# A change to a kernel

A Trainium2 kernel in Tile. Each change is traced through the code before it is run; then its result is given, and at the end why.

## The inputs

The reference program's inputs, by name, type and shape:

~~~text
L0_attn_a_hidden_states: float32 [2, 512, 512]
L0_attn_a_q_codes: int32 [512, 4096]
L0_attn_a_q_scales: float32 [4, 4096]
L0_attn_a_k_codes: int32 [512, 1024]
L0_attn_a_k_scales: float32 [4, 1024]
L0_attn_a_v_codes: int32 [512, 1024]
L0_attn_a_v_scales: float32 [4, 1024]
L0_attn_a_o_codes: int32 [4096, 512]
L0_attn_a_o_scales: float32 [32, 512]
L0_attn_b_Wq: float32 [512, 512]
L0_attn_b_Wk: float32 [512, 128]
L0_attn_b_Wv: float32 [512, 128]
L0_attn_b_Wo: float32 [512, 512]
L0_ffn_gate_w: float32 [8, 512]
L0_ffn_lora_A: float32 [8, 64, 512]
L0_ffn_lora_B: float32 [8, 512, 64]
~~~

## The kernel

This version passes the check below.

~~~python
from contextlib import ExitStack
import numpy as np
import concourse.bass as bass
import concourse.tile as tile
from concourse import mybir
from concourse.bass import ts
from concourse.masks import make_causal_mask, make_identity
from concourse._compat import with_exitstack
F32 = mybir.dt.float32
I32 = mybir.dt.int32
F32R = mybir.dt.float32r
AF = mybir.ActivationFunctionType
ALU = mybir.AluOpType
AX = mybir.AxisListType
PSUM = bass.MemoryType.PSUM
P = 128
B, S, DM = 2, 512, 512
NT = S // P
NC = DM // P
A_NH, A_NKV, A_HD = 32, 8, 128
A_G = A_NH // A_NKV
U = 512
B_NH, B_NKV, B_HD = 32, 8, 16
B_G = B_NH // B_NKV
STRIP = 32
NE, RANK = 8, 64
EPS = 1e-5
MASK = -1e30
@with_exitstack
def kernel_body(
    ctx: ExitStack,
    tc: tile.TileContext,
    x_in: bass.AP,
    q_codes: bass.AP,
    q_scales: bass.AP,
    k_codes: bass.AP,
    k_scales: bass.AP,
    v_codes: bass.AP,
    v_scales: bass.AP,
    o_codes: bass.AP,
    o_scales: bass.AP,
    wq_b: bass.AP,
    wkv_b: bass.AP,
    wo_b: bass.AP,
    gate_w: bass.AP,
    lora_a: bass.AP,
    lora_b: bass.AP,
    rope_a: bass.AP,
    rope_b: bass.AP,
    out: bass.AP,
):
    nc = tc.nc
    const = ctx.enter_context(tc.tile_pool(name="const", bufs=1))
    big = ctx.enter_context(tc.tile_pool(name="big", bufs=2))
    small = ctx.enter_context(tc.tile_pool(name="small", bufs=4))
    x = {}
    def load_x(which, b, pool, tag):
        xb = pool.tile([P, NT, DM], F32, tag=tag, name=f"x_{which}_{b}")
        for t in range(NT):
            nc.sync.dma_start(xb[:, t, :], x_in[b, ts(t, P), :])
            x[b, t] = xb[:, t, :]
    ident = const.tile([P, P], F32, tag="ident", name="ident")
    make_identity(nc, ident)
    mask = const.tile([P, P], F32, tag="mask", name="mask")
    make_causal_mask(nc, mask, MASK)
    tri = const.tile([P, S], F32, tag="tri", name="tri")
    nc.gpsimd.memset(tri[:, : S - P], 0.0)
    nc.gpsimd.tensor_copy(tri[:, S - P :], mask)
    eps = const.tile([P, 1], F32, tag="eps", name="eps")
    nc.gpsimd.memset(eps, EPS)
    root = const.tile([P, 1], F32, tag="root", name="root")
    nc.scalar.activation(root, eps, AF.Sqrt)
    order = const.tile([P, NE], F32, tag="order", name="order")
    for e in range(NE):
        nc.gpsimd.memset(order[:, e : e + 1], float(NE - e))
    def norm_transposed(b, which, pool, tag, take=None):
        var = small.tile([P, NT, 2], F32, tag="mv", name=f"mv_{which}_{b}")
        for t in range(NT):
            st = small.tile([P, 6], F32, tag="st", name=f"st_{which}_{b}_{t}")
            nc.vector.bn_stats(st, x[b, t])
            nc.vector.bn_aggr(var[:, t, :], st)
        std = small.tile([P, NT], F32, tag="std", name=f"std_{which}_{b}")
        nc.scalar.activation(std, var[:, :, 1], AF.Sqrt, bias=eps)
        rstd = small.tile([P, NT], F32, tag="rstd", name=f"rstd_{which}_{b}")
        nc.vector.reciprocal(rstd, std)
        xT = None if take else xtp.tile([P, NC, S], F32, tag="xnT", name=f"xnT_{which}_{b}")
        for t in range(NT):
            xn = x[b, t] if take else lnp.tile([P, DM], F32, tag="xn", name=f"xn_{which}_{b}_{t}")
            nc.vector.tensor_scalar(
                xn, x[b, t], var[:, t, 0:1], rstd[:, t : t + 1], ALU.subtract, ALU.mult
            )
            pt = pool.tile([P, NC, P], F32, tag=tag, name=f"pxT_{which}_{b}_{t}")
            for c in range(NC):
                nc.tensor.transpose(pt[:, c, :], xn[:, ts(c, P)], ident)
            if take:
                take(t, pt)
            else:
                nc.scalar.copy(xT[:, :, ts(t, P)], pt)
        return xT
    homes, banks, lora = {}, [], {}
    def place(kind, shape, name):
        if kind == "bank":
            pool, tag = banks[0]
            banks.append(banks.pop(0))
        else:
            pool, tag = homes[kind]
        return pool.tile(shape, F32, tag=tag, name=name)
    gw = const.tile([P, NC, STRIP], F32, tag="gw", name="gw")
    nc.gpsimd.memset(gw, 0.0)
    fold = const.tile([P, NE], F32, tag="fold", name="fold")
    nc.vector.tensor_reduce(
        fold, ident.rearrange("p (c e) -> p e c", e=STRIP)[:, :NE, :], AX.X, ALU.add
    )
    gate = ctx.enter_context(tc.tile_pool(name="gate", bufs=1))
    def load_lora(pool, tags):
        for k, src in (("a", lora_a), ("b", lora_b)):
            if k in tags:
                lora[k] = pool.tile([P, NC, DM], F32, tag=tags[k], name=f"lora_{k}")
                nc.sync.dma_start(lora[k], src.rearrange("(c p) n -> p c n", p=P))
    def halves(src, hi, lo):
        nc.scalar.copy(hi, src)
        nc.vector.tensor_tensor(lo, src, hi.bitcast(F32), ALU.subtract)
    MM = 0.9
    def norm_parts(b, which):
        var = small.tile([P, NT, 2], F32, tag="mv", name=f"mv_{which}_{b}")
        for t in range(NT):
            st = small.tile([P, 6], F32, tag="st", name=f"st_{which}_{b}_{t}")
            nc.vector.bn_stats(st, x[b, t])
            nc.vector.bn_aggr(var[:, t, :], st)
        std = small.tile([P, NT], F32, tag="std", name=f"std_{which}_{b}")
        nc.scalar.activation(std, var[:, :, 1], AF.Sqrt, bias=eps)
        rstd = small.tile([P, NT], F32, tag="rstd", name=f"rstd_{which}_{b}")
        nc.vector.reciprocal(rstd, std)
        yield 7.0
        xT = place("xT", [P, NC, S], f"xnT_{which}_{b}")
        for t in range(NT):
            xn = place("xn", [P, DM], f"xn_{which}_{b}_{t}")
            nc.vector.tensor_scalar(
                xn, x[b, t], var[:, t, 0:1], rstd[:, t : t + 1], ALU.subtract, ALU.mult
            )
            pt = place("bank", [P, NC, P], f"pxT_{which}_{b}_{t}")
            for c in range(NC):
                nc.tensor.transpose(pt[:, c, :], xn[:, ts(c, P)], ident)
            nc.scalar.copy(xT[:, :, ts(t, P)], pt)
            yield MM
        return xT
    def experts(b, which, store):
        xT = yield from norm_parts(b, which)
        nm = f"{which}_{b}"
        def st(tag, n=1):
            return gate.tile([P, NT, n], F32, tag=tag, name=f"{tag}_{nm}")
        def each(a):
            return a.to_broadcast([P, NT, NE])
        pg = place("bank", [P, S], f"pg_{nm}")
        for c in range(NC):
            nc.tensor.matmul(pg[ts(c, STRIP)], gw[:, c, :], xT[:, c, :], start=True, stop=True)
        shares = place("xn", [P, S], f"shares_{nm}")
        nc.scalar.copy(shares, pg)
        yield MM
        hT = place("hT", [P, NC, S], f"hT_{nm}")
        def ranks(er):
            ph = place("bank", [P, S], f"ph_{nm}_{er}")
            for c in range(NC):
                nc.tensor.matmul(
                    ph, lora["a"][:, c, ts(er, P)], xT[:, c, :], start=(c == 0), stop=(c == NC - 1)
                )
                if c == NC - 1:
                    nc.scalar.copy(hT[:, er, :], ph)
                yield MM
        yield from ranks(0)
        lg = place("bank", [P, NT, NE], f"lg_{nm}")
        for t in range(NT):
            nc.tensor.matmul(lg[:, t, :], shares[:, ts(t, P)], fold, start=True, stop=True)
        mx, pr, den, rden = st("gmx"), st("gp", NE), st("gden"), st("grden")
        nc.vector.tensor_reduce(mx, lg, AX.X, ALU.max)
        nc.vector.tensor_tensor(pr, lg, each(mx), ALU.subtract)
        nc.scalar.activation(pr, pr, AF.Exp)
        nc.vector.tensor_reduce(den, pr, AX.X, ALU.add)
        nc.vector.reciprocal(rden, den)
        nc.vector.tensor_tensor(pr, pr, each(rden), ALU.mult)
        yield MM
        best, hot = [], []
        left = pr
        for n in range(2):
            m, key, km, oh = st(f"m{n}"), st(f"key{n}", NE), st(f"km{n}"), st(f"oh{n}", NE)
            nc.vector.tensor_reduce(m, left, AX.X, ALU.max)
            nc.vector.tensor_tensor(key, left, each(m), ALU.is_equal)
            nc.vector.tensor_tensor(
                key, key, order.unsqueeze(1).to_broadcast([P, NT, NE]), ALU.mult
            )
            nc.vector.tensor_reduce(km, key, AX.X, ALU.max)
            nc.vector.tensor_tensor(oh, key, each(km), ALU.is_equal)
            best.append(m)
            hot.append(oh)
            if n == 0:
                left = st("left", NE)
                nc.vector.scalar_tensor_tensor(left, oh, -2.0, pr, ALU.mult, ALU.add)
        tot, rtot, w = st("tot"), st("rtot"), st("gw", NE)
        nc.vector.tensor_tensor(tot, best[0], best[1], ALU.add)
        nc.vector.reciprocal(rtot, tot)
        nc.vector.tensor_tensor(w, hot[0], hot[1], ALU.add)
        nc.vector.tensor_tensor(w, w, pr, ALU.mult)
        nc.vector.tensor_tensor(w, w, each(rtot), ALU.mult)
        for er in range(1, NC):
            yield from ranks(er)
        for t in range(NT):
            we = place("we", [P, NE, RANK], f"we_{nm}_{t}")
            nc.gpsimd.tensor_copy(we, w[:, t, :].unsqueeze(2).to_broadcast([P, NE, RANK]))
            wef = we.rearrange("p e r -> p (e r)")
            tp = place("bank", [P, NC, P], f"wT_{nm}_{t}")
            for er in range(NC):
                nc.tensor.transpose(tp[:, er, :], wef[:, ts(er, P)], ident)
            part = hT[:, :, ts(t, P)]
            nc.vector.tensor_tensor(part, part, tp, ALU.mult)
            yield MM
        for t in range(NT):
            py = place("bank", [P, DM], f"py_{nm}_{t}")
            for c in range(NC):
                nc.tensor.matmul(
                    py, hT[:, c, ts(t, P)], lora["b"][:, c, :], start=(c == 0), stop=(c == NC - 1)
                )
                if c == NC - 1:
                    nc.vector.tensor_tensor(x[b, t], x[b, t], py, ALU.add)
                    if store:
                        nc.sync.dma_start(out[b, ts(t, P), :], x[b, t])
                yield MM
    with ExitStack() as actx:
        xp = actx.enter_context(tc.tile_pool(name="xa", bufs=1))
        kvp = actx.enter_context(tc.tile_pool(name="kv", bufs=4))
        tabs = actx.enter_context(tc.tile_pool(name="tabs", bufs=1))
        rp = actx.enter_context(tc.tile_pool(name="rope", bufs=2))
        qtp = actx.enter_context(tc.tile_pool(name="qT", bufs=4))
        pp = actx.enter_context(tc.tile_pool(name="p", bufs=2))
        ptp = actx.enter_context(tc.tile_pool(name="pT", bufs=2))
        atp = actx.enter_context(tc.tile_pool(name="attnT", bufs=2))
        accp = actx.enter_context(tc.tile_pool(name="acc", bufs=1))
        wkvp = actx.enter_context(tc.tile_pool(name="wkv", bufs=2))
        wpool = actx.enter_context(tc.tile_pool(name="w", bufs=4))
        ps_tp = actx.enter_context(tc.tile_pool(name="ps_tp", bufs=2, space=PSUM))
        ps_o = actx.enter_context(tc.tile_pool(name="ps_o", bufs=2, space=PSUM))
        ps_mm = actx.enter_context(tc.tile_pool(name="ps_mm", bufs=2, space=PSUM))
        ps_sc = actx.enter_context(tc.tile_pool(name="ps_sc", bufs=2, space=PSUM))
        def own_scales(scales, rows, what):
            sc = rp.tile([P, P], F32, tag="own", name=f"rows_{what}")
            nc.sync.dma_start(sc[:rows], scales.rearrange("u (r d) -> (u r) d", d=P))
            tp = ps_o.tile([P, P], F32, tag="o", name=f"ps_s_{what}")
            nc.tensor.transpose(tp[:, :rows], sc[:rows], ident[:rows, :rows])
            own = tabs.tile([P, P], F32, tag=f"s{what}", name=f"s_{what}")
            nc.vector.tensor_copy(own[:, :rows], tp[:, :rows])
            return own
        def whole(codes, u, what, pool=wpool, gpsimd=False):
            cd = big.tile([P, NC * U], I32, tag="big", name=f"codes_{what}_{u}")
            nc.sync.dma_start(cd, codes[u])
            w = pool.tile([P, NC, U], F32R, tag="w", name=f"w_{what}_{u}")
            wf = w.rearrange("p c n -> p (c n)")
            if gpsimd:
                nc.gpsimd.tensor_scalar(wf, cd, -8.0, 1.0, ALU.add, ALU.mult)
            else:
                nc.scalar.activation(wf, cd, AF.Copy, bias=-8.0)
            return w
        wkv, xh, xl, own = {}, {}, {}, {}
        load_x("a", 0, ptp, "pT")
        own["k"] = own_scales(k_scales, 2 * 4 * NC, "k")
        wkv["k"] = whole(k_codes, 0, "k", wkvp, gpsimd=True)
        own["q"] = own_scales(q_scales, 8 * 4 * NC, "q")
        wq = {0: whole(q_codes, 0, "q")}
        load_x("a", 1, ptp, "pT")
        def two_parts(b):
            xh[b] = xp.tile([P, NC, S], F32R, tag=f"xh{b}", name=f"xh_{b}")
            xl[b] = xp.tile([P, NC, S], F32R, tag=f"xl{b}", name=f"xl_{b}")
            norm_transposed(
                b, "a", ps_tp, "tp",
                lambda t, pt: halves(pt, xh[b][:, :, ts(t, P)], xl[b][:, :, ts(t, P)]),
            )
        two_parts(0)
        tab = tabs.tile([P, 2, S], F32, tag="tab", name="tab")
        nc.sync.dma_start(tab, rope_a)
        own["v"] = own_scales(v_scales, 2 * 4 * NC, "v")
        wkv["v"] = whole(v_codes, 0, "v", wkvp, gpsimd=True)
        two_parts(1)
        so = own_scales(o_scales, A_NH * NC, "o")
        acc = {b: accp.tile([P, NC, S], F32, tag=f"acc{b}", name=f"acc_{b}") for b in range(B)}
        def projected(kind, w, u, h, b, nm):
            r = rp.tile([P, S], F32, tag=f"r{kind}", name=f"r_{nm}")
            for c in range(NC):
                ps = ps_mm.tile([P, S], F32, tag="mm", name=f"ps_{nm}_{c}")
                nc.tensor.matmul(ps, w[:, c, ts(h, A_HD)], xh[b][:, c, :], start=True, stop=False)
                nc.tensor.matmul(ps, w[:, c, ts(h, A_HD)], xl[b][:, c, :], start=False, stop=True)
                n = (u * NC + c) * 4 + h
                s = own[kind][:, n : n + 1]
                if c == 0:
                    nc.scalar.activation(r, ps, AF.Copy, scale=s)
                else:
                    nc.vector.scalar_tensor_tensor(r, ps, s, r, ALU.mult, ALU.add)
                yield
            return r
        def rotated(dst, kind, w, u, h, b, nm):
            r = yield from projected(kind, w, u, h, b, nm)
            rs = rp.tile([P, S], F32, tag=f"rs{kind}", name=f"rs_{nm}")
            nc.vector.tensor_tensor(rs[0:64], r[64:128], tab[64:128, 1, :], ALU.mult)
            nc.vector.tensor_tensor(rs[64:128], r[0:64], tab[0:64, 1, :], ALU.mult)
            nc.gpsimd.tensor_tensor(r, r, tab[:, 0, :], ALU.mult)
            nc.gpsimd.tensor_tensor(dst, r, rs, ALU.add)
            yield
        def values_of(dst, w, u, h, b, nm):
            r = yield from projected("v", w, u, h, b, nm)
            tp = ps_tp.tile([P, NT, P], F32, tag="tp", name=f"tp_{nm}")
            for t in range(NT):
                nc.tensor.transpose(tp[:, t, :], r[:, ts(t, P)], ident)
            nc.scalar.copy(dst, tp)
            yield
        def softmaxed(prs, qT, kT, nm):
            for i in range(NT):
                n = (i + 1) * P
                if i % 2 == 0:
                    den = small.tile([P, 2], F32, tag="den", name=f"den_{nm}_{i}")
                sc = ps_sc.tile([P, S], F32, tag="sc", name=f"sc_{nm}_{i}")
                nc.tensor.matmul(sc[:, :n], qT[:, ts(i, P)], kT[:, :n], start=True, stop=True)
                nmx = small.tile([P, 1], F32, tag="nmx", name=f"nmx_{nm}_{i}")
                nc.vector.tensor_tensor_reduce(
                    sc[:, :n], sc[:, :n], tri[:, S - n :], -(A_HD**-0.5), 3e38,
                    ALU.add, ALU.min, nmx,
                )
                pr = pp.tile([P, n], F32, tag=f"p{i}", name=f"p_{nm}_{i}")
                nc.scalar.activation(
                    pr, sc[:, :n], AF.Exp, bias=nmx, scale=-1.0,
                    accum_out=den[:, i % 2 : i % 2 + 1],
                )
                prs.append(pr)
                if i % 2:
                    rden = small.tile([P, 2], F32, tag="rden", name=f"rden_{nm}_{i}")
                    nc.vector.reciprocal(rden, den)
                    for j in (i - 1, i):
                        nc.gpsimd.tensor_scalar(
                            prs[j], prs[j], rden[:, j % 2 : j % 2 + 1], 1.0, ALU.mult, ALU.mult
                        )
                yield
        def weighted(ah, al, prs, v, nm):
            pT = ptp.tile([P, NT, S], F32, tag="pT", name=f"pT_{nm}")
            for i in range(NT):
                tp = ps_tp.tile([P, NT, P], F32, tag="tp", name=f"tp_{nm}_{i}")
                for j in range(i + 1):
                    nc.tensor.transpose(tp[:, j, :], prs[i][:, ts(j, P)], ident)
                nc.scalar.copy(pT[:, 0 : i + 1, ts(i, P)], tp[:, 0 : i + 1, :])
                yield
            av = ps_tp.tile([P, S], F32, tag="tp", name=f"av_{nm}")
            for j in range(NT):
                nc.tensor.matmul(
                    av[:, j * P :], v[:, j, :], pT[:, j, j * P :], start=(j == 0), stop=(j == NT - 1)
                )
            halves(av, ah, al)
            yield
        def output(w, h, head, b, ah, al, nm):
            for n in range(NC):
                ps = ps_o.tile([P, S], F32, tag="o", name=f"ps_o_{nm}_{n}")
                nc.tensor.matmul(ps, w[:, h, ts(n, P)], ah, start=True, stop=False)
                nc.tensor.matmul(ps, w[:, h, ts(n, P)], al, start=False, stop=True)
                s, to = so[:, head * NC + n : head * NC + n + 1], acc[b][:, n, :]
                if head == 0:
                    nc.scalar.activation(to, ps, AF.Copy, scale=s)
                elif n == 0:
                    part = rp.tile([P, S], F32, tag="part", name=f"part_{nm}")
                    nc.scalar.activation(part, ps, AF.Copy, scale=s)
                    nc.gpsimd.tensor_tensor(to, to, part, ALU.add)
                else:
                    nc.vector.scalar_tensor_tensor(to, ps, s, to, ALU.mult, ALU.add)
                yield
        def in_turn(*stages):
            stages = list(stages)
            while stages:
                stages = [st for st in stages if next(st, stages) is not stages]
        def added(b):
            for t in range(NT):
                tp = place("bank", [P, NC, P], f"px_{b}_{t}")
                for n in range(NC):
                    nc.tensor.transpose(tp[:, n, :], acc[b][:, n, ts(t, P)], ident)
                nc.vector.tensor_tensor(
                    x[b, t], x[b, t], tp.rearrange("p n f -> p (n f)"), ALU.add
                )
                yield
        def paired(stage):
            for _ in range(4):
                next(stage, None)
                next(stage, None)
                yield
        kTs, vs = {}, {}
        def keys_values(g):
            u, h = divmod(g, 4)
            if g == 4:
                wkv["k"] = whole(k_codes, u, "k", wkvp)
                wkv["v"] = whole(v_codes, u, "v", wkvp)
            for b in range(B):
                kTs[g, b] = kvp.tile([P, S], F32, tag="kT", name=f"kT_{g}_{b}")
                vs[g, b] = kvp.tile([P, NT, P], F32, tag="v", name=f"v_{g}_{b}")
                yield from rotated(kTs[g, b], "k", wkv["k"], u, h, b, f"k_{g}_{b}")
                yield from values_of(vs[g, b], wkv["v"], u, h, b, f"v_{g}_{b}")
        def chain(*stages):
            for stage in stages:
                yield from stage
        def some(stage, n):
            for _ in range(n):
                next(stage, None)
                yield
        more = keys_values(0)
        in_turn(some(more, 5))
        units = [(g, b, h) for g in range(A_NKV) for b in range(B) for h in range(A_G)]
        wo, qTs, prs, ats = {}, {}, {}, {}
        for n in range(len(units) + 4):
            turn = []
            def at(lag):
                if 0 <= n - lag < len(units):
                    g, b, h = units[n - lag]
                    return (g, b, h, f"{g}_{b}_{h}")
            if at(3):
                g, b, h, nm = at(3)
                ats[g, b, h] = [
                    atp.tile([P, S], F32R, tag=f"a{k}", name=f"a{k}_{nm}") for k in "hl"
                ]
                turn.append(weighted(*ats[g, b, h], prs.pop((g, b, h)), vs[g, b], nm))
            if at(0):
                g, b, h, nm = at(0)
                if (b, h) == (0, 0):
                    if g:
                        wq[g] = whole(q_codes, g, "q")
                    wo[g] = whole(o_codes, g, "o")
                    after = keys_values(g + 1) if g + 1 < A_NKV else iter(())
                    more = chain(more, after)
                qTs[g, b, h] = qtp.tile([P, S], F32, tag="qT", name=f"qT_{nm}")
                turn.append(rotated(qTs[g, b, h], "q", wq[g], g, h, b, f"q_{nm}"))
            if at(4):
                g, b, h, nm = at(4)
                turn.append(output(wo[g], h, g * A_G + h, b, *ats.pop((g, b, h)), nm))
            if at(2):
                g, b, h, nm = at(2)
                prs[g, b, h] = []
                turn.append(softmaxed(prs[g, b, h], qTs.pop((g, b, h)), kTs[g, b], nm))
            turn.append(some(more, 3 + (units[min(n, 63)][0] == 0)))
            if n == 60:
                nc.sync.dma_start(gw[:, :, :NE], gate_w)
                load_lora(wkvp, {"a": "w", "b": "w"})
                for b in range(B):
                    load_x("r", b, big, "big")
                homes.update(xT=(wpool, "w"), hT=(wpool, "w"), xn=(rp, "rq"), we=(rp, "rsq"))
                banks[:] = [(ps_mm, "mm"), (ps_sc, "sc")]
                early = chain(added(0), experts(0, "f1", False))
            if n >= 64:
                turn.append(paired(early))
            in_turn(*turn)
        in_turn(added(1), early)
    xtp = ctx.enter_context(tc.tile_pool(name="xnT", bufs=2))
    w2 = ctx.enter_context(tc.tile_pool(name="w2", bufs=1))
    load_lora(w2, {"a": "la"})
    wq2 = w2.tile([P, NC, DM], F32, tag="wq2", name="wq2")
    nc.sync.dma_start(wq2, wq_b.rearrange("(c p) n -> p c n", p=P))
    wkv2 = w2.tile([P, NC, 256], F32, tag="wkv2", name="wkv2")
    nc.sync.dma_start(wkv2, wkv_b.rearrange("(c p) n -> p c n", p=P))
    tabb = w2.tile([P, NT, 4, B_HD], F32, tag="tabb", name="tabb")
    nc.sync.dma_start(tabb, rope_b)
    load_lora(w2, {"b": "lb"})
    wo2 = w2.tile([P, NC, DM], F32, tag="wo2", name="wo2")
    for sp in range(4):
        for par in range(2):
            at = sp * STRIP + par * B_HD
            for kh in range(2):
                nc.sync.dma_start(
                    wo2[at : at + B_HD, 2 * kh : 2 * kh + 2, :],
                    wo_b.rearrange("(k s g r d) n -> k s r d g n", k=2, s=4, g=2, r=2)[kh, sp, par],
                )
    HALF = P // 2
    NQ = 4
    qs = [w2.tile([P, 2, S], F32, tag=f"qs{n}", name=f"qs_{n}") for n in range(NQ)]
    ks = [w2.tile([P, 4, S], F32, tag=f"ks{n}", name=f"ks_{n}") for n in range(2)]
    vpads = [
        w2.tile([P, NT, 2, 4, STRIP], F32, tag=f"vpad{n}", name=f"vpad_{n}") for n in range(B)
    ]
    for pad in (*ks, *qs, *vpads):
        nc.gpsimd.memset(pad, 0.0)
    for pad in ks:
        for sp in range(4):
            at = (1 - sp % 2) * HALF
            nc.gpsimd.memset(pad[at : at + 2, sp, :], -1.0)
    for pad in vpads:
        for t in range(NT):
            for kh in range(2):
                nc.gpsimd.memset(pad[:, t, kh, :, B_HD : B_HD + 1], 1.0)
    temps = ctx.enter_context(tc.tile_pool(name="temps", bufs=4))
    wep = ctx.enter_context(tc.tile_pool(name="we", bufs=2))
    bp = ctx.enter_context(tc.tile_pool(name="b", bufs=1))
    hp = ctx.enter_context(tc.tile_pool(name="hT", bufs=1))
    hlp = ctx.enter_context(tc.tile_pool(name="hl", bufs=2))
    ptp = ctx.enter_context(tc.tile_pool(name="pT2", bufs=6))
    ps_x = ctx.enter_context(tc.tile_pool(name="ps_x", bufs=5, space=PSUM))
    ps_n = ctx.enter_context(tc.tile_pool(name="ps_n", bufs=1, space=PSUM))
    ps_f = ctx.enter_context(tc.tile_pool(name="ps_f", bufs=2, space=PSUM))
    homes.update(xT=(xtp, "xnT"), xn=(temps, "t"), hT=(hp, "hT"), we=(wep, "we"))
    ALONE, BESIDE = [(ps_x, "x")], [(ps_f, "f")]
    banks[:] = ALONE
    def rope_heads(ps, nh, t, first, nm):
        hd = B_HD // 2
        src = ps.rearrange("p (h d) -> p h d", d=B_HD)
        rc = temps.tile([P, B_NH, B_HD], F32, tag="t", name=f"rc_{nm}")
        rs = temps.tile([P, B_NH, B_HD], F32, tag="t", name=f"rs_{nm}")
        cos, sin = tabb[:, t, first : first + 1, :], tabb[:, t, first + 1 : first + 2, :]
        nc.vector.tensor_tensor(rc[:, :nh], src, cos.to_broadcast([P, nh, B_HD]), ALU.mult)
        for to, of in ((0, hd), (hd, 0)):
            nc.vector.tensor_tensor(
                rs[:, :nh, to : to + hd],
                src[:, :, of : of + hd],
                sin[:, :, to : to + hd].to_broadcast([P, nh, hd]),
                ALU.mult,
            )
        nc.gpsimd.tensor_tensor(rc[:, :nh], rc[:, :nh], rs[:, :nh], ALU.add)
        return rc.rearrange("p h d -> p (h d)")
    qTs, khls = {}, {}
    def projections(b):
        xT = yield from norm_parts(b, "b")
        v = vpads[b]
        khl = khls[b] = bp.tile([P, 2, S], F32R, tag="khl", name=f"khl_{b}")
        def keys_turned(t, rk):
            tp = place("bank", [P, P], f"tpk_{b}_{t}")
            nc.tensor.transpose(tp, rk[:, :P], ident)
            halves(tp, khl[:, 0, ts(t, P)], khl[:, 1, ts(t, P)])
        old = None
        for t in range(NT):
            nm = f"b_{b}_{t}"
            pkv = place("bank", [P, DM], f"pkv_{nm}")
            for c in range(NC):
                nc.tensor.matmul(
                    pkv[:, :256], xT[:, c, ts(t, P)], wkv2[:, c, :], start=(c == 0), stop=(c == NC - 1)
                )
                if c == 1:
                    yield MM
            rk = rope_heads(pkv[:, 0:128], B_NKV, t, 0, f"k{nm}")
            for kh in range(2):
                nc.scalar.copy(
                    v[:, t, kh, :, :B_HD],
                    pkv[:, 128 + kh * 64 : 192 + kh * 64].rearrange("p (s d) -> p s d", d=B_HD),
                )
            if old:
                keys_turned(*old)
            old = t, rk
            yield MM
        qT = qTs[b] = bp.tile([P, NC, S], F32, tag=f"qT{b}", name=f"qT_{b}")
        def queries_turned(t, rq):
            tp = place("bank", [P, NC, P], f"tpq_{b}_{t}")
            for c in range(NC):
                nc.tensor.transpose(tp[:, c, :], rq[:, ts(c, P)], ident)
            nc.scalar.copy(qT[:, :, ts(t, P)], tp)
        for t in range(NT):
            nm = f"b_{b}_{t}"
            pq = place("bank", [P, DM], f"pq_{nm}")
            for c in range(NC):
                nc.tensor.matmul(
                    pq, xT[:, c, ts(t, P)], wq2[:, c, :], start=(c == 0), stop=(c == NC - 1)
                )
                if c == 0 and t == 0:
                    keys_turned(*old)
                if c == NC - 1:
                    rq = rope_heads(pq, B_NH, t, 2, f"q{nm}")
                yield MM
            if t:
                queries_turned(*old)
                yield 0.5
            old = t, rq
        yield 3 * MM
        queries_turned(*old)
    pairs = [
        (b, kh, g, pr) for b in range(B) for kh in range(2) for g in range(B_G) for pr in range(2)
    ]
    STEPS, LEAD, HELD = 3, 6, 1
    hls, mms, nums, oNs, pTs = {}, {}, {}, {}, {}
    dens = {}
    def keys_in(b, kh):
        for sp in range(4):
            for n in range(4):
                at, of = (sp % 2) * HALF + n * B_HD, (kh * 4 + sp) * B_HD
                nc.sync.dma_start(
                    ks[kh][at : at + B_HD, sp, :], khls[b][of : of + B_HD, n // 2, :].bitcast(F32)
                )
    def queries_halved(p):
        b, kh, g, _ = pairs[p]
        hl = hlp.tile([P, 2, S], F32R, tag="hl", name=f"hl_{p}")
        halves(qTs[b][:, kh * 2 + g // 2, :], hl[:, 0, :], hl[:, 1, :])
        for n in range(4):
            hls[p + n] = hl
    def queries_in(p):
        _, _, g, pr = pairs[p]
        hl = hls.pop(p)
        for h in range(2):
            of = ((g % 2) * 4 + pr * 2 + h) * B_HD
            for n in range(4):
                at = h * HALF + n * B_HD
                nc.sync.dma_start(
                    qs[p % NQ][at : at + B_HD, h, :], hl[of : of + B_HD, n % 2, :].bitcast(F32)
                )
    def maxima():
        for p, (b, kh, g, pr) in enumerate(pairs):
            q, k = qs[p % NQ].bitcast(F32R), ks[kh].bitcast(F32R)
            top = small.tile([P, NT, 2], F32, tag="top", name=f"top_{p}")
            for tiles in ((0, 1), (3,), (2,)):
                sc = [
                    ps_x.tile([P, S], F32, tag="x", name=f"sc_b_{p}_{tiles[0]}_{h}")
                    for h in range(2)
                ]
                parts, at = [], 0
                for i in tiles:
                    n = (i + 1) * P
                    parts += [(i, n, h, sc[h][:, at : at + n]) for h in range(2)]
                    at += n
                for i, n, h, part in parts:
                    rows = ts(h, HALF)
                    nc.tensor.matmul(
                        part, q[rows, h, ts(i, P)], k[rows, pr * 2 + h, :n], start=True, stop=True
                    )
                for i, n, h, part in parts:
                    nc.vector.tensor_tensor_reduce(
                        part, part, tri[:, S - n :], 1.0, -3e38, ALU.add, ALU.max,
                        top[:, i, h : h + 1],
                    )
                if tiles == (2,):
                    mm = mms[p] = small.tile([P, NT, 2, 2], F32R, tag="mm", name=f"mm_{p}")
                    nc.vector.tensor_copy(mm[:, :, :, 0], top)
                    nc.vector.tensor_tensor(
                        mm[:, :, :, 1], top, mm[:, :, :, 0].bitcast(F32), ALU.subtract
                    )
                yield
    def maxima_in(p):
        mm = mms.pop(p).bitcast(F32).rearrange("p t h n -> p t (h n)")
        tp = ps_f.tile([P, S], F32, tag="f", name=f"tpm_{p}")
        for t in range(NT):
            nc.tensor.transpose(tp[:4, ts(t, P)], mm[:, t, :], ident)
        rows = temps.tile([P, S], F32, tag="t", name=f"mrow_{p}")
        nc.scalar.copy(rows[:4], tp[:4])
        for h in range(2):
            at = (1 - h) * HALF
            nc.sync.dma_start(qs[p % NQ][at : at + 2, h, :], rows[2 * h : 2 * h + 2, :])
    due = []
    def probabilities():
        for p, (b, kh, g, pr) in enumerate(pairs):
            q, k = qs[p % NQ].bitcast(F32R), ks[kh].bitcast(F32R)
            for tiles in ((0,), (1,), (3, 2)):
                wide = sum(S - j * P for j in tiles)
                for h in range(2):
                    sp = pr * 2 + h
                    st = ps_x.tile([P, S], F32, tag="x", name=f"st_b_{p}_{tiles[0]}_{h}")
                    pT = ptp.tile(
                        [P, wide], F32, tag=f"pT{wide}", name=f"pT_b_{p}_{tiles[0]}_{h}",
                        bufs=6 if wide == S else 10,
                    )
                    at = 0
                    for j in tiles:
                        n = S - j * P
                        nc.tensor.matmul(
                            st[:, at : at + n], k[:, sp, ts(j, P)], q[:, h, j * P :],
                            start=True, stop=True,
                        )
                        pTs[b, kh, g, j, sp] = pT[:, at : at + n]
                        at += n
                    nc.scalar.activation(pT, st[:, :wide], AF.Exp)
                    diag = pT[:, : len(tiles) * P].rearrange("p (m n) -> p m n", n=P)
                    nc.gpsimd.affine_select(
                        diag, diag, [[0, len(tiles)], [1, P]], ALU.is_ge, 0.0,
                        base=0, channel_multiplier=-1,
                    )
                if pr == 1:
                    for j in sorted(tiles):
                        pT4 = [pTs.pop((b, kh, g, j, n)) for n in range(4)]
                        due.append(lambda a=(b, kh, g, j, pT4): weighted_b(*a))
                yield
    def weighted_b(b, kh, g, j, pT):
        first, last = j == 0, j == NT - 1
        if first:
            nums[b, kh, g] = ps_n.tile([P, S], F32, tag="num", name=f"num_b_{b}_{kh}_{g}")
        for sp in range(4):
            nc.tensor.matmul(
                nums[b, kh, g][ts(sp, STRIP), j * P :], vpads[b][:, j, kh, sp, :], pT[sp],
                start=first, stop=last,
            )
        if not last:
            return
        c, par = kh * 2 + g // 2, g % 2
        if par == 0:
            got = oNs[b, c] = bp.tile([P, S], F32, tag="oN", name=f"oN_b_{b}_{c}", bufs=6)
        else:
            got = temps.tile([P, S], F32, tag="t", name=f"o1_b_{b}_{c}")
        nc.scalar.copy(got, nums.pop((b, kh, g)))
        if par == 0:
            dens[b, c] = bp.tile([P, S], F32, tag=f"dens{c % 2}", name=f"dens_b_{b}_{c}")
            nc.gpsimd.memset(dens[b, c], 1.0)
        for sp in range(4):
            at = sp * STRIP
            nc.sync.dma_start(
                dens[b, c][at + par : at + par + 1, :], got[at + B_HD : at + B_HD + 1, :]
            )
        if par == 1:
            for sp in range(4):
                at = sp * STRIP
                nc.sync.dma_start(oNs[b, c][at + B_HD : at + STRIP, :], got[at : at + B_HD, :])
            quotients.append(divided(b, c))
    quotients = []
    def divided(b, c):
        for _ in range(2):
            yield MM
        rden = temps.tile([P, S], F32, tag="t", name=f"rden_b_{b}_{c}")
        for n in range(2):
            part = ts(n, S // 2)
            nc.vector.reciprocal(rden[:, part], dens[b, c][:, part])
            yield MM
        rb = temps.tile([P, S], F32, tag="t", name=f"rb_b_{b}_{c}")
        nc.vector.stream_shuffle(rb, rden, [par for par in range(2) for _ in range(B_HD)])
        yield MM
        nc.vector.tensor_tensor(oNs[b, c], oNs[b, c], rb, ALU.mult)
    def output_b(b, cs):
        for i in range(NT):
            po = place("bank", [P, DM], f"po_{b}_{i}_{cs[0]}")
            for c in cs:
                nc.tensor.matmul(
                    po, oNs[b, c][:, ts(i, P)], wo2[:, c, :], start=(c == cs[0]), stop=(c == cs[-1])
                )
                if c == cs[-1]:
                    nc.vector.tensor_tensor(x[b, i], x[b, i], po, ALU.add)
                yield MM
    def run(*stages):
        stages = list(stages)
        while stages:
            stages = [st for st in stages if next(st, stages) is not stages]
    def chain(*stages):
        for st in stages:
            yield from st
    def parts(stage, n):
        for _ in range(n):
            next(stage, None)
    later, now = experts(1, "f1", False), projections(0)
    parts(later, 6)
    while next(now, None) is not None:
        parts(now, 1)
        parts(later, 1)
    for kh in range(2):
        keys_in(0, kh)
    queries_halved(0)
    for p in range(2):
        queries_in(p)
    ms, ps = maxima(), probabilities()
    total = len(pairs) * STEPS
    half = total // 2
    banks[:] = BESIDE
    side = chain(later, projections(1))
    pace, left, col = 0.95, 0.0, 0.0
    for step in range(total + LEAD):
        with tc.manual_schedule(engines={mybir.EngineType.PE}):
            if step == half - 8:
                run(side)
                keys_in(1, 0)
                side = iter(())
            if step == half + 2:
                side = output_b(0, (0, 1))
                pace, left = 0.8, 0.0
            if step == half + LEAD + 4:
                side = chain(side, output_b(0, (2,)))
                keys_in(1, 1)
            if step == half + LEAD + 10:
                side = chain(side, output_b(0, (3,)), experts(0, "f2", True))
                pace, left = 1.0, 0.0
            if step == total:
                side = chain(output_b(1, (0, 1)), side)
                pace, left = 1.4, 0.0
            quotients[:] = [q for q in quotients if next(q, None) is not None]
            p, at = divmod(step + STEPS, STEPS)
            if at == 0 and p + 1 < len(pairs) and p + 1 >= 2:
                if (p + 1) % 4 == 0:
                    queries_halved(p + 1)
            if at == 0 and 2 <= p < len(pairs):
                queries_in(p)
            p, at = divmod(step - 4, STEPS)
            if at == 0 and 0 <= p < len(pairs):
                maxima_in(p)
            if LEAD <= step:
                next(ps)
            if step < total:
                next(ms)
            col += 2 / 3
            while col >= 1:
                col -= 1
                if len(due) > HELD:
                    due.pop(0)()
            left += pace
            while left > 0:
                got = next(side, None)
                if got is None:
                    left = 0.0
                else:
                    left -= got
    banks[:] = ALONE
    while due:
        due.pop(0)()
    run(*quotients)
    parts(side, 6)
    run(output_b(1, (2, 3)))
    run(side, experts(1, "f2", True))
def _rope_a():
    f4 = np.float32
    inv = (f4(1.0) / f4(10000.0) ** (np.arange(0, A_HD, 2, dtype=f4) / f4(A_HD))).astype(f4)
    f = np.arange(S, dtype=f4)[:, None] * inv[None, :]
    cos, sin = np.cos(f.astype(np.float64)).T, np.sin(f.astype(np.float64)).T
    c, s = np.concatenate([cos, cos]), np.concatenate([sin, -sin])
    return np.ascontiguousarray(np.stack([c, s], axis=1).astype(f4))
def _rope_b():
    f4 = np.float32
    theta, factor, hi, lo, length = f4(500000.0), f4(32.0), f4(4.0), f4(1.0), f4(1024.0)
    idx = np.arange(0, B_HD, 2, dtype=f4) / f4(B_HD)
    freq = (f4(1.0 / (2.0 * np.pi)) * theta ** (-idx)).astype(f4)
    low, high = f4(1.0 / 1024.0), f4(4.0 / 1024.0)
    scaled = np.where(freq < low, freq / factor, freq)
    smooth = np.clip((length * freq - lo) / (hi - lo), f4(0.0), f4(1.0))
    mid = (f4(1.0) - smooth) * (freq / factor) + smooth * freq
    freq = np.where((freq >= low) & (freq <= high), mid, scaled).astype(f4)
    phase = (f4(2.0 * np.pi) * np.arange(S, dtype=f4))[:, None] * freq[None, :]
    cos, sin = np.cos(phase.astype(np.float64)), np.sin(phase.astype(np.float64))
    c, s = np.concatenate([cos, cos], axis=1), np.concatenate([-sin, sin], axis=1)
    scale = B_HD**-0.5
    tab = np.stack([c, s, c * scale, s * scale], axis=1).astype(f4)
    return np.ascontiguousarray(tab.reshape(NT, P, 4, B_HD).transpose(1, 0, 2, 3))
def _codes_in(codes, split):
    a = codes.reshape(NC, P, -1, U)
    if split:
        a = a.reshape(NC, P, -1, 4, A_HD // 2, 2).swapaxes(4, 5)
    return a.reshape(NC, P, -1, U).transpose(2, 1, 0, 3).reshape(-1, P, NC * U)
def _scales_in(scales, split):
    a = scales
    if split:
        a = a.reshape(NC, -1, 4, A_HD // 2, 2).swapaxes(3, 4)
    return a.reshape(NC, -1, U).transpose(1, 0, 2).reshape(-1, NC * U)
def kernel(**inputs):
    import concourse.bacc as _bacc
    from concourse.bass_utils import run_bass_kernel_spmd as _run
    a = {name: np.asarray(v) for name, v in inputs.items()}
    pa, pb, pf = "L0_attn_a_", "L0_attn_b_", "L0_ffn_"
    laid = {"x": a[pa + "hidden_states"]}
    for w in "qkv":
        laid[w + "_codes"] = _codes_in(a[f"{pa}{w}_codes"], w != "v")
        laid[w + "_scales"] = _scales_in(a[f"{pa}{w}_scales"], w != "v")
    laid["o_codes"] = (
        a[pa + "o_codes"].reshape(A_NKV, A_G, P, DM).transpose(0, 2, 1, 3).reshape(A_NKV, P, A_G * DM)
    )
    laid["o_scales"] = a[pa + "o_scales"].reshape(A_NKV, A_G * DM)
    laid["wq_b"] = (
        a[pb + "Wq"].reshape(DM, 2, 4, B_G, B_HD).transpose(0, 1, 3, 2, 4).reshape(DM, DM)
    )
    laid["wkv_b"] = np.concatenate([a[pb + "Wk"], a[pb + "Wv"]], axis=1)
    laid["wo_b"] = a[pb + "Wo"]
    laid["gate_w"] = a[pf + "gate_w"].reshape(NE, NC, P).transpose(2, 1, 0)
    laid["lora_a"] = a[pf + "lora_A"].reshape(NE * RANK, DM).T
    laid["lora_b"] = a[pf + "lora_B"].transpose(0, 2, 1).reshape(NE * RANK, DM)
    laid["rope_a"] = _rope_a()
    laid["rope_b"] = _rope_b()
    nc = _bacc.Bacc("TRN2", target_bir_lowering=False, num_devices=1)
    arrays, args = {}, []
    for name, v in laid.items():
        v = np.ascontiguousarray(v)
        arrays[f"in_{name}_dram"] = v
        args.append(
            nc.dram_tensor(
                f"in_{name}_dram", v.shape, mybir.dt.from_np(v.dtype), kind="ExternalInput"
            ).ap()
        )
    args.append(nc.dram_tensor("out_0_dram", (B, S, DM), F32, kind="ExternalOutput").ap())
    with tile.TileContext(nc) as tc:
        kernel_body(tc, *args)
    r = _run(nc, [arrays], core_ids=[0])
    return r.results[0]["out_0_dram"]
~~~

## The check

Each version is built for the chip and then run in the instruction-level simulator with its race detector on. The run must end, and the outputs must be finite and agree with the reference within bounds. A version can fail by a data race, a semaphore race, a deadlock, NaN or inf, wrong values, a read of memory that it has not written, or a refusal by the build. The simulator fills memory that was never written with NaN and refuses most reads of bytes that still belong to an earlier tile. Tile gives a tile its slot at its first write; tiles of one tag take their slots in the order in which the code first writes them, while other ready work may be reordered; a deadlock over slots is found when the kernel is built. The race detector takes semaphore waits and drains, with what follows from them, as order. Queue order serves between TensorE's matmuls and transposes, except in the row-tile case below; on another engine it does not order a compute instruction's write after an earlier compute instruction's read, whatever the distance. It also counts as data races, when nothing orders them, two engines on one PSUM bank and 32-partition quadrant, reads included; two matmuls from different row tiles of one tiling mode into one bank and quadrant; and two Pool instructions in which different Q7 cores both read or both write the same 16 partitions, the cores being counted from each operand's start partition. A wait on an engine's compute instruction covers its earlier compute instructions. Most reads of SBUF or PSUM bytes last written under another tensor's name are refused, padding included.

## Change 1, to the kernel above

~~~diff
--- before.py
+++ after.py
@@ -483,7 +483,7 @@
         for t in range(NT):
             for kh in range(2):
                 nc.gpsimd.memset(pad[:, t, kh, :, B_HD : B_HD + 1], 1.0)
-    temps = ctx.enter_context(tc.tile_pool(name="temps", bufs=4))
+    temps = ctx.enter_context(tc.tile_pool(name="temps", bufs=3))
     wep = ctx.enter_context(tc.tile_pool(name="we", bufs=2))
     bp = ctx.enter_context(tc.tile_pool(name="b", bufs=1))
     hp = ctx.enter_context(tc.tile_pool(name="hT", bufs=1))
@@ -498,7 +498,7 @@
     def rope_heads(ps, nh, t, first, nm):
         hd = B_HD // 2
         src = ps.rearrange("p (h d) -> p h d", d=B_HD)
-        rc = temps.tile([P, B_NH, B_HD], F32, tag="t", name=f"rc_{nm}")
+        rc = temps.tile([P, B_NH, B_HD], F32, tag="rc", name=f"rc_{nm}", bufs=2)
         rs = temps.tile([P, B_NH, B_HD], F32, tag="t", name=f"rs_{nm}")
         cos, sin = tabb[:, t, first : first + 1, :], tabb[:, t, first + 1 : first + 2, :]
         nc.vector.tensor_tensor(rc[:, :nh], src, cos.to_broadcast([P, nh, B_HD]), ALU.mult)
@@ -629,7 +629,7 @@
         tp = ps_f.tile([P, S], F32, tag="f", name=f"tpm_{p}")
         for t in range(NT):
             nc.tensor.transpose(tp[:4, ts(t, P)], mm[:, t, :], ident)
-        rows = temps.tile([P, S], F32, tag="t", name=f"mrow_{p}")
+        rows = temps.tile([P, S], F32, tag="rows", name=f"mrow_{p}", bufs=1)
         nc.scalar.copy(rows[:4], tp[:4])
         for h in range(2):
             at = (1 - h) * HALF
@@ -645,7 +645,7 @@
                     st = ps_x.tile([P, S], F32, tag="x", name=f"st_b_{p}_{tiles[0]}_{h}")
                     pT = ptp.tile(
                         [P, wide], F32, tag=f"pT{wide}", name=f"pT_b_{p}_{tiles[0]}_{h}",
-                        bufs=6 if wide == S else 10,
+                        bufs=6 if wide == S else 8,
                     )
                     at = 0
                     for j in tiles:
@@ -697,7 +697,7 @@
                 at = sp * STRIP
                 nc.sync.dma_start(oNs[b, c][at + B_HD : at + STRIP, :], got[at : at + B_HD, :])
             quotients.append(divided(b, c))
-    quotients = []
+    quotients, ready = [], set()
     def divided(b, c):
         for _ in range(2):
             yield MM
@@ -710,7 +710,9 @@
         nc.vector.stream_shuffle(rb, rden, [par for par in range(2) for _ in range(B_HD)])
         yield MM
         nc.vector.tensor_tensor(oNs[b, c], oNs[b, c], rb, ALU.mult)
+        ready.add((b, c))
     def output_b(b, cs):
+        assert all((b, c) in ready for c in cs)
         for i in range(NT):
             po = place("bank", [P, DM], f"po_{b}_{i}_{cs[0]}")
             for c in cs:
@@ -740,28 +742,27 @@
     queries_halved(0)
     for p in range(2):
         queries_in(p)
+    parts(later, 7)
     ms, ps = maxima(), probabilities()
     total = len(pairs) * STEPS
     half = total // 2
     banks[:] = BESIDE
     side = chain(later, projections(1))
-    pace, left, col = 0.95, 0.0, 0.0
+    pace, left, col = 1.2, 0.0, 0.0
     for step in range(total + LEAD):
         with tc.manual_schedule(engines={mybir.EngineType.PE}):
-            if step == half - 8:
+            if step == half - STEPS * 2:
                 run(side)
                 keys_in(1, 0)
-                side = iter(())
-            if step == half + 2:
                 side = output_b(0, (0, 1))
-                pace, left = 0.8, 0.0
-            if step == half + LEAD + 4:
+                pace, left = 0.7, 0.0
+            if step == half + LEAD:
                 side = chain(side, output_b(0, (2,)))
                 keys_in(1, 1)
             if step == half + LEAD + 10:
                 side = chain(side, output_b(0, (3,)), experts(0, "f2", True))
-                pace, left = 1.0, 0.0
-            if step == total:
+                pace, left = 0.9, 0.0
+            if step == total - 8:
                 side = chain(output_b(1, (0, 1)), side)
                 pace, left = 1.4, 0.0
             quotients[:] = [q for q in quotients if next(q, None) is not None]
~~~

### Trace

1. The diff, in order:
- `temps` bufs 4 → 3, so tag `t` has three 2048 B slots.
- `rc` moves to tag `rc`, bufs 2.
- `mrow` moves to tag `rows`, bufs 1.
- The 384-wide pT tag goes from bufs 10 to 8.
- A `ready` set is added; `output_b` asserts on it at its first `next`.
- `parts(later, 7)` is added before the loop, while `banks` is still ALONE.
- First pace 0.95 → 1.2. `run(side)` and `keys_in(1, 0)` move from step 40 to 42, and `output_b(0, (0, 1))` from 50 to 42 with pace 0.7.
- `output_b(0, (2,))` and `keys_in(1, 1)` move from 58 to 54.
- Pace from step 64 is 0.9. The switch to `output_b(1, (0, 1))` moves from 96 to 88.

2. Space, in bytes per partition, padded to 32.
- const 3712, big 16384, small 1280, gate 1184, xnT 16384.
- w2: 37888 for weights and table, 16384 qs, 16384 ks, 8192 vpads, giving 78848.
- temps 6144+4096+2048 = 12288, we 4096, hT 8192, hl 8192.
- b: 4096+16384+12288+4096 = 36864.
- pT: 6·2048 + 8·1536 = 24576.
- The sum is 212000. The Trainium skill's SBUF page gives about 208 KiB usable, 212992. It fits by about 800.

3. Tag `rc`, two slots. `rope_heads` for t writes a new `rc` while `old` is still held, then `keys_turned(*old)` frees the old one: two live. The last rk is turned at `c == 0 and t == 0`, before the first rq is written. In the query loop rq0 and rq1 are live, then rq0 is turned before rq2. Two suffice.

4. Tags `rows` and `t`. `mrow` p is freed by its two DMAs into `qs[p % NQ]`. The earlier readers there, the probabilities of pair p-4, stand earlier in the PE order. In `t`, only `shares` is held across yields; xn, rs, `o1` and rb free themselves through instructions not behind a later tile, rden through the shuffle that writes rb. At most `shares`, rden and rb are needed together, with `o1` freed by DMAs. No cycle appears.

5. pT384 with 8 slots. Let k = step - 6. `col` starts .667, 1.333, .9999999, so after the first trips credits fall at step%3 = 0 and 1. For group 0: j0 runs at k=4, j1 at 6, j2 at 7, j3 at 9. The tiles of k=1 and k=4 are free after k=6. At k=8 the live tiles are those of k=2, 5, 7 and 8, two each, making 8. At k=9, j3 frees four; k=11 peaks at 8 again. It exactly fits a free pool.

6. Can the assert fire? The j3 pop of (b, c) falls at step 48b+12c+21, and `divided` reaches `ready.add` on its sixth `next`, at 48b+12c+27. That gives (0,0) 27, (0,1) 39, (0,2) 51, (0,3) 63, (1,0) 75, (1,1) 87, (1,2) 99. First nexts are at 42, 54, 64 and 88, each after the `quotients[:]` line has run. (1,3) is finished by `run(*quotients)`. The assert holds.

7. Moved inputs.
- `queries_halved(16)` runs at step 42 (p=15), after `qTs[1]` is written: the side work ends at step 40, and `run(side)` finds nothing left.
- `keys_in(1, 0)` at 42 follows the last use of ks[0] by b=0 (step 29) and precedes maxima of pair 16 at step 48.
- `keys_in(1, 1)` at 54 follows the probabilities of pair 15, whose last trip is k=47, step 53.

8. `parts(later, 7)`. Experts yields: 5 norm, 1 pg, 4 ranks, 1 lg, 12 ranks, 4 wT, 16 py. Before the loop: 6 + 17 + 7 = 30, which is 27 plus three into py_0. Its `x` bank stays open with c=3 due at step 0. Five `x` slots less one leave four for the two `sc` tiles, so this closes.

9. The switch at 88: what is open in `ps_f` (bufs=2)? `output_b(0, (0, 1))` ends by step 52 and `output_b(0, (2,))` by 59, leaving `left` 0. At step 64 pace is 0.9 and a yield is 0.9, so one yield per step: `output_b(0, (3,))` takes 64 to 67. Step 68 yields 7.0, leaving -6.1. Adding 0.9 per step, `left` becomes 0.2 at step 75, and each later step takes exactly one yield: 75-78 transposes, 79 pg, 80-83 ranks(0), 84 lg, 85, 86, 87 are c=0,1,2 of `ph_f2_0_1`. At step 88 its c=3 matmul and its copy have not been issued. One `f` slot is held.

10. After the switch `side = chain(output_b(1, (0, 1)), side)`, so ph's c=3 stands behind all eight yields of `output_b`. Pace 1.4, left 0.
- Step 88: `maxima_in(28)` takes the second `f` slot and frees it through the ACT copy. Then 1.4 → .5 → -.4: po_0 c0 and c1, closed.
- Step 89: 1.0 → .1 → -.8: po_1 c0 and c1, closed.
- Step 90: .6 → -.3: po_2 c0 only. po_2 is open.
- Step 91: 87/3 = 29, at 0, so `maxima_in(29)` runs before the side work. `tp = ps_f.tile(... tag="f")` needs a third slot.

11. Can one be freed? po_2 is freed by the add after c1, issued later in step 91; ph by a copy after c3, later still. Both wait for PE instructions behind the tpm_29 transposes, and the loop is under `tc.manual_schedule(engines={mybir.EngineType.PE})`. Its body is not printed; the name and its use fix PE in code order within each step, and ph's c3, at step 93, stands behind the probabilities of pair 29, which need tpm_29. The transposes wait for a slot, and the matmuls that would free it stand behind them: a cycle.

12. Does the same hazard sit in the earlier timing? There pace is 1.0 from step 64 and the switch comes at 96. After 32 steps, 10.6 + .9m ≥ 32 gives m = 24, which ends exactly on a wT yield with no accumulation open. So only po and tpm share `ps_f`, and two slots are enough. The hazard comes from the new step and pace.

13. Weighing: space fits, the asserts hold, and pT and `t` slots close. The three live `ps_f` tiles at step 91 against two slots are fixed by Python counts, and do not depend on timing. The forecast is a slot deadlock found at build; the remaining doubt is whether the PE order under `manual_schedule` is strict.

Verdict before the run: it deadlocks (chance of passing: 7 in 100).

### Result

The version deadlocked.

~~~text
DeadlockException: Deadlock detected!
Tile we_f2_0_2_12029 (needed by I-12030, InstTensorCopy from kernel.py::208) is waiting for a slot of tag 'we' of pool 'we' (bufs=2); all of that tag's slots are held by we_f2_0_0_11969, we_f2_0_1_12003.
Tile tpm_29_11738 (needed by I-11739, InstMatmult from kernel.py::631) is waiting for a slot of tag 'f' of pool 'ps_f' (bufs=2); all of that tag's slots are held by ph_f2_0_1_11557, po_1_2_0_11733.
If the tiles on a line above must be live at the same time, raise bufs= for their tag or give some of them another tag.
  line 868, in kernel: with tile.TileContext(nc) as tc:
~~~

## Trying a fix

Steps 9 to 11 of the trace found this. `tpm_29` waits for tag `f` of `ps_f` (bufs=2), held by `ph_f2_0_1` and `po_1_2_0`; the stalled `we_f2_0_2` copy is downstream, its two slots being freed by later transposes. `if step == total - 8:` splits `ph_f2_0_1` before c=3. The switch needs a closed accumulation.

~~~diff
--- before.py
+++ after.py
@@ -763,5 +763,5 @@
                 side = chain(side, output_b(0, (3,)), experts(0, "f2", True))
                 pace, left = 0.9, 0.0
-            if step == total - 8:
+            if step == total - 7:
                 side = chain(output_b(1, (0, 1)), side)
                 pace, left = 1.4, 0.0
~~~

Step 88 now issues c=3 and the copy of `ph_f2_0_1`, so the switch at 89 parks `experts` with no `f` tile open. `maxima_in(29)` at 91 meets no open side tile, `po_1_2_0` opens after it, and later steps hold one side tile plus `tpm`. (1, 1) is ready at 87. No space changes. By the loop's end `f2_0` is already in its py matmuls. The remaining doubt is a fault past step 91 that the deadlock hid, such as pT384's exact fit. Chance of passing: 86 in 100.

The patched version passed the check.

The run confirms that the switch at 89 removes the deadlock and that the check finds no later fault; the patched version was not run on a chip. It does not separate two effects of the line: `ph_f2_0_1` is closed before the switch, and `po_1_2_0` opens after `tpm_29` instead of before it. By the count, either alone would leave two tiles at step 91. So "The switch needs a closed accumulation" is stricter than the rule: an open one may stand across the switch if no second side tile is open when `maxima_in` comes. The patch cures the fault and gives up one step of the earlier switch, 89 in place of 88. It stays tied to the pace: another retiming could again leave two side tiles open at a `maxima_in`. Finishing the open accumulation before the `chain` would be another place to mend.

## Why change 1 failed

The rule comes from the code's order and the message: a tile must not wait for a slot whose release stands behind it on an ordered engine. `maxima_in` and `place("bank", ...)` share the two slots of tag `f`, so the side work may hold at most one when the transposes come.

In the original kernel, the step 96 switch fell on a `wT` yield with no accumulation open.

On a chip. The build stops while the instructions are being ordered, so no program exists and nothing reaches a chip.

The trace in hindsight. The forecast was right, with the right cause. Steps 9 to 11 decided it, and the recount agrees.

Step 4 is false in "only `shares` is held across yields": `divided` also holds rden and rb across yields.

Step 11 rested on the unprinted body of `manual_schedule`; the message is consistent with strict PE order. The trace did not foresee the `we` line. The patched version's pass is consistent with the closures of space, the assert and the pT slots, since its one changed line leaves the pools alone and (1, 1) is ready at 87, before the switch at 89.

To carry over. When a change retimes interleaved generators under a fixed PE order, count step by step, from each switch on, which accumulations in a shared PSUM tag are half issued when a further tile of that tag is placed. If they fill `bufs` and every release stands behind the new tile in the fixed order, the build deadlocks.
